# A change to a kernel

A Trainium2 kernel in raw Bass. Each change is traced through the code before it is run; then its result is given, and at the end why.

## The inputs

From the reference program:

~~~python
kernel_name = 'mk_adaln_d2_jaxref_r8_9b8a67'
~~~

The reference program's inputs, by name, type and shape:

~~~text
L0_attn_x: float32 [1, 2048, 128]
L0_attn_A_log: float32 [256, 16]
L0_attn_W_in: float32 [128, 512]
L0_attn_b_in: float32 [512]
L0_attn_conv_w: float32 [256, 1, 3]
L0_attn_conv_b: float32 [256]
L0_attn_W_x: float32 [256, 96]
L0_attn_W_dt: float32 [64, 256]
L0_attn_b_dt: float32 [256]
L0_attn_W_out: float32 [256, 128]
L0_attn_b_out: float32 [128]
L0_ffn_Wg: float32 [8, 128]
L0_ffn_W1: float32 [8, 352, 128]
L0_ffn_W2: float32 [8, 128, 352]
L0_ffn_W3: float32 [8, 352, 128]
L0_c: float32 [1, 128]
L0_wmod: float32 [128, 768]
L1_attn_Wq: float32 [128, 1024]
L1_attn_Wk: float32 [128, 1024]
L1_attn_Wv: float32 [128, 1024]
L1_attn_Wo: float32 [1024, 128]
L1_attn_bo: float32 [128]
L1_attn_P: float32 [32, 64]
L1_ffn_router_w: float32 [8, 128]
L1_ffn_router_b: float32 [8]
L1_ffn_w_gate: float32 [8, 256, 128]
L1_ffn_w_up: float32 [8, 256, 128]
L1_ffn_w_down: float32 [8, 128, 256]
L1_c: float32 [1, 128]
L1_wmod: float32 [128, 768]
~~~

## The kernel

This version passes the check below. Parts that the changes do not touch are left out, as marked.

~~~python
import math
from contextlib import ExitStack
# ... lines 3 to 8 stand in the diff
AX = mybir.AxisListType
ds = bass.ds
P = 128
T = 2048
CH = 512
NC = T // CH
TPC = CH // P
NT = T // P
# ... lines 17 to 21 left out
NE = 8
H0 = 352
H1 = 256
# ... lines 25 to 29 left out
DN = DH ** -0.25
RATIO = M ** -0.5
def hidden_tiles(width):
    return [(j, min(P, width - j)) for j in range(0, width, P)]
def build(nc, a, out):
    top = ExitStack()
    with top:
        def sb(name, shape, dt=F32, on=top):
            return on.enter_context(nc.sbuf_tensor(name, shape, dt))
        def sem(name):
            return top.enter_context(nc.semaphore(name))
# ... lines 41 to 46 stand in the diff
        mean_w = sb("mean_w", [P, P])
        ones = sb("ones", [P, P])
        ln_eps = sb("ln_eps", [P, 1])
# ... lines 50 to 52 left out
        mod = sb("mod", [P, 2, 6])
        hot = sb("hot", [96, 32])
        gtmp = sb("gtmp", [P, 2, 2, 2])
        wg = sb("wg", [P, 2, NE])
# ... lines 57 to 66 stand in the diff
                sq = sb(f"sq_{tag}", [P, T], on=ctx)
                mean_ready = sem(f"mean_ready_{tag}")
                centred = sem(f"centred_{tag}")
                squared = sem(f"squared_{tag}")
                var_ready = sem(f"var_ready_{tag}")
# ... lines 72 to 77 stand in the diff
                    for c in range(NC):
                        pe.matmul(PS[:, c * CH:(c + 1) * CH], mean_w[:], x[:, c * CH:(c + 1) * CH],
                                  start=True, stop=True).then_inc(mean_ready, 1)
                    for c in range(NC):
                        pe.wait_ge(squared, c + 1)
                        pe.matmul(PS[:, (NC + c) * CH:(NC + c + 1) * CH], mean_w[:], sq[:, c * CH:(c + 1) * CH],
                                  start=True, stop=True).then_inc(var_ready, 1)
                @block.vector
                def _(dve):
                    for c in range(NC):
                        dve.wait_ge(mean_ready, c + 1)
                        dve.tensor_tensor(xc[:, c * CH:(c + 1) * CH], x[:, c * CH:(c + 1) * CH], PS[:, c * CH:(c + 1) * CH],
                                          ALU.subtract).then_inc(centred, 1)
                    for c in range(NC):
# ... lines 92 to 97 stand in the diff
                        act.wait_ge(centred, c + 1)
                        act.activation(sq[:, c * CH:(c + 1) * CH], xc[:, c * CH:(c + 1) * CH],
                                       ACT.Square).then_inc(squared, 1)
# ... lines 101 to 104 left out
                    for c in range(NC):
                        act.wait_ge(log_ready, c + 1)
                        act.activation(sq[:, c * CH:(c + 1) * CH], sq[:, c * CH:(c + 1) * CH], ACT.Exp,
                                       scale=-0.5).then_inc(rstd_ready, 1)
                    for c in range(NC):
# ... lines 110 to 117 stand in the diff
                pr = sb(f"pr_{tag}", [P, NT, NE], on=ctx)
                eq = sb(f"eq_{tag}", [P, NT, NE], on=ctx)
                oh = sb(f"oh_{tag}", [P, 2, NT, NE], on=ctx)
# ... lines 121 to 123 left out
                cwt = sb(f"cwt_{tag}", [NE, T], on=ctx)
                mid = sb(f"mid_{tag}", [NE, T], BF16, on=ctx)
                logits_ready = sem(f"logits_ready_{tag}")
                shifted = sem(f"shifted_{tag}")
                exp_ready = sem(f"exp_ready_{tag}")
                chain = sem(f"route_step_{tag}")
# ... lines 130 to 135 stand in the diff
                    for t in range(NT):
                        mm = pe.matmul(PS[:, t * NE:(t + 1) * NE], h[:, t * P:(t + 1) * P], wg[:, layer, :],
                                       start=True, stop=True, skip_group_check=True)
                    mm.then_inc(logits_ready, 1)
                    pe.wait_ge(cw_ready, 1)
                    for t in range(NT):
                        mm = pe.transpose(PS[0:NE, (CH + t * P):(CH + (t + 1) * P)], eq[:, t, :], ident[:])
                    mm.then_inc(cwt_psum, 1)
                @block.gpsimd
                def _(pool):
                    for e in range(NE):
# ... lines 147 to 156 stand in the diff
                    def wide(v):
                        return v.unsqueeze(2).broadcast_to([P, NT, NE])
# ... lines 159 to 164 left out
                    if with_bias:
                        step(dve.tensor_tensor(lg[:], psl, rb[:].unsqueeze(1).broadcast_to([P, NT, NE]), ALU.add))
                    else:
                        step(dve.tensor_copy(lg[:], psl))
                    step(dve.tensor_reduce(st[:, 0, :], lg[:], axis=AX.X, op=ALU.max))
                    dve.tensor_tensor(lg[:], lg[:], wide(st[:, 0, :]), ALU.subtract).then_inc(shifted, 1)
                    dve.wait_ge(exp_ready, 1)
                    step(dve.tensor_reduce(st[:, 1, :], pr[:], axis=AX.X, op=ALU.add))
                    step(dve.reciprocal(st[:, 2, :], st[:, 1, :]))
                    step(dve.tensor_tensor(pr[:], pr[:], wide(st[:, 2, :]), ALU.mult))
                    dve.wait_ge(order_ready, 2)
                    left = pr
                    for k in range(2):
                        step(dve.tensor_reduce(st[:, 3 + k, :], left[:], axis=AX.X, op=ALU.max))
                        step(dve.tensor_tensor(eq[:], left[:], wide(st[:, 3 + k, :]), ALU.is_equal))
                        step(dve.tensor_tensor(eq[:], eq[:], order[:].unsqueeze(1).broadcast_to([P, NT, NE]),
                                               ALU.mult))
                        step(dve.tensor_reduce(st[:, 5, :], eq[:], axis=AX.X, op=ALU.max))
                        step(dve.tensor_tensor(oh[:, k], eq[:], wide(st[:, 5, :]), ALU.is_equal))
                        if k == 0:
                            step(dve.scalar_tensor_tensor(rest[:], oh[:, 0], -2.0, pr[:], ALU.mult, ALU.add))
                            left = rest
                    step(dve.scalar_tensor_tensor(st[:, 6, :], st[:, 3, :], den_eps, st[:, 4, :], ALU.add, ALU.add))
                    step(dve.reciprocal(st[:, 7, :], st[:, 6, :]))
                    step(dve.tensor_tensor(oh[:, 0], oh[:, 0], oh[:, 1], ALU.add))
                    step(dve.tensor_tensor(oh[:, 0], oh[:, 0], pr[:], ALU.mult))
                    dve.tensor_tensor(eq[:], oh[:, 0], wide(st[:, 7, :]), ALU.mult).then_inc(cw_ready, 1)
                    dve.wait_ge(cwt_psum, 1)
                    step(dve.tensor_copy(cwt[:], PS[0:NE, CH:CH + T]))
                    step(dve.tensor_copy(cw_split[0:NE, :], cwt[:]))
                    step(dve.tensor_tensor(cwt[:], cwt[:], cw_split[0:NE, :], ALU.subtract))
# ... lines 196 to 212 stand in the diff
                spread_ready = sem(f"spread_ready_{tag}")
                silu_ready = sem(f"silu_ready_{tag}")
# ... lines 215 to 237 stand in the diff
                                pe.matmul(bank(BW), sel[:, e, :], cw_split[:, ds(c * CH, CH)],
# ... lines 239 to 265 stand in the diff
                    with pool.Fori(0, NC) as c:
                        for i, (e, j, o, m) in enumerate(tiles):
                            pool.wait_ge(silu_ready, c * NI + (RG + i + 1))
                            if j == 0:
                                pool.wait_ge(cwb_ready, c * NE + (e + 2))
                            pool.wait_ge(hid_ready, c * NI + i + (RU - RH + 1))
                            pool.tensor_tensor(sw[0:m, i % RH, :], sg[0:m, i % RH, :], cwb[0:m, e % RW, :],
                                               ALU.mult).then_inc(weighed, 1)
                @block.vector
# ... lines 275 to 291 stand in the diff
        conv_w = sb("conv_w", [P, HV, KW], on=ab)
        conv_b = sb("conv_b", [P, HV], on=ab)
# ... lines 294 to 313 left out
        blk = ExitStack()
        with blk:
            block = blk.enter_context(nc.Block())
            @block.sync
            def _(sp):
                for dst, src in small_loads:
                    sp.dma_start(dst, src).then_inc(s_load, 16)
            @block.gpsimd
            def _(pool):
                pool.memset(ident[:], 0.0).then_inc(s_const, 1)
                pool.memset(ones[:], 1.0).then_inc(s_const, 1)
                pool.memset(mean_w[:], 1.0 / P).then_inc(s_const, 1)
                pool.memset(ln_eps[:], LN_EPS).then_inc(s_const, 1)
                pool.memset(hot[:], 0.0).then_inc(s_const, 1)
                pool.wait_ge(s_const, 5)
                pool.affine_select(out=ident[:], in_=ident[:], compare_op=ALU.not_equal, fill=1.0,
                                   base=0, pattern=[[-1, P]], channel_multiplier=1).then_inc(s_const, 1)
                for g in range(3):
                    pool.affine_select(out=hot[:], in_=hot[:], compare_op=ALU.not_equal, fill=1.0,
                                       base=-32 * g, pattern=[[-1, 32]], channel_multiplier=1).then_inc(s_const, 1)
                    pool.wait_ge(s_const, 7 + g)
            @block.scalar
            def _(act):
                act.wait_ge(s_load, n_small)
                act.activation(cvec[:], cvec[:], ACT.Silu).then_inc(s_silu_c, 1)
                act.activation(a_neg[:], a_neg[:], ACT.Exp).then_inc(s_silu_c, 1)
            @block.tensor
            def _(pe):
                pe.wait_ge(s_silu_c, 1)
                for l in range(2):
                    for k in range(6):
                        mm = pe.matmul(PS[:, 6 * l + k:6 * l + k + 1], wmod[:, l, k * P:(k + 1) * P],
                                       cvec[:, l:l + 1], start=True, stop=True, skip_group_check=True)
                mm.then_inc(s_mod, 1)
            @block.vector
            def _(dve):
                dve.wait_ge(s_mod, 1)
                dve.tensor_copy(mod[:], PS[:, 0:12].rearrange("p (l k) -> p l k", l=2)).then_inc(s_gate, 1)
                dve.wait_ge(s_gate, 1)
                gates = mod[:, :, 2:6:3]
                dve.scalar_tensor_tensor(gtmp[:, 0], gates, -1.0, gates, ALU.mult, ALU.max).then_inc(s_gate, 1)
                dve.tensor_scalar(gtmp[:, 1], gates, 0.0, 2.0, ALU.is_ge, ALU.mult).then_inc(s_gate, 1)
                dve.wait_ge(s_gate, 3)
                dve.tensor_scalar(gtmp[:, 1], gtmp[:, 1], -1.0, None, ALU.add).then_inc(s_gate, 1)
                dve.wait_ge(s_gate, 4)
                dve.scalar_tensor_tensor(gates, gtmp[:, 0], 0.25, gtmp[:, 1], ALU.max, ALU.mult).then_inc(s_gate, 1)
                dve.tensor_scalar(mod[:, :, 1:6:3], mod[:, :, 1:6:3], 1.0, None, ALU.add).then_inc(s_gate, 1)
                dve.wait_ge(s_gate, 6)
                dve.tensor_tensor(ga_b[:], mod[:, 0, 2:3], b_out[:], ALU.mult).then_inc(s_setup, 1)
                dve.wait_ge(s_silu_c, 2)
                dve.tensor_scalar(a_neg[:], a_neg[:], -1.0, None, ALU.mult).then_inc(s_setup, 1)
# ... lines 365 to 372 left out
        def scan_inputs():
            ctx = ExitStack()
            with ctx:
# ... lines 376 to 400 left out
                def _(pool):
                    pool.memset(ur[:, :, 0:KW - 1], 0.0).then_inc(pad_ready, 1)
# ... lines 403 to 426 left out
                def _(act):
# ... lines 428 to 432 left out
                    with act.Fori(0, NC) as c:
# ... lines 434 to 441 left out
                        for j in range(HV):
                            act.wait_ge(conv_ready, c * HV + (j + 1))
                            act.activation(u[:, j, ds(c * CH, CH)], cv[:, j, :], ACT.Silu).then_inc(u_ready, 1)
                        act.wait_ge(xp_ready, c + 1)
                        act.activation(dt[:, ds(c * CH, CH)], bank(4)[0:RK], ACT.Copy).then_inc(xp_read, 1)
                        act.activation(bc[:, ds(c * CH, CH)], bank(4)[RK:RK + 2 * NS], ACT.Copy).then_inc(xp_read, 1)
# ... lines 448 to 458 left out
                def _(dve):
                    dve.sem_inc(v_max, HV)
                    dve.wait_ge(pad_ready, 1)
                    with dve.Fori(0, NC) as c:
                        for j in range(HV):
                            dve.wait_ge(ur_ready, c * HV + (HV + j + 1))
                            dve.tensor_scalar(taps[:, j, :], ur[:, j, ds(c * CH, CH)], conv_w[:, j, 0:1],
                                              conv_b[:, j:j + 1], ALU.mult, ALU.add).then_inc(conv_step, 1)
                            dve.wait_ge(conv_step, c * 2 * HV + (2 * j + 1))
                            dve.scalar_tensor_tensor(taps[:, j, :], ur[:, j, ds(c * CH + 1, CH)],
                                                     conv_w[:, j, 1:2], taps[:, j, :],
                                                     ALU.mult, ALU.add).then_inc(conv_step, 1)
                            dve.wait_ge(conv_step, c * 2 * HV + (2 * j + 2))
                            dve.wait_ge(u_ready, c * HV + (j + 1))
                            dve.scalar_tensor_tensor(cv[:, j, :], ur[:, j, ds(c * CH + 2, CH)], conv_w[:, j, 2:3],
                                                     taps[:, j, :], ALU.mult, ALU.add).then_inc(conv_ready, 1)
# ... lines 475 to 478 left out
                    dve.tensor_tensor(bc[:], bc[:], bc_split[0:2 * NS, :], ALU.subtract).then_inc(split_step, 1)
# ... lines 480 to 484 left out
                    with dve.Fori(0, NC) as c:
                        for j in range(HV):
                            dve.wait_ge(v_abs, c * HV + (HV + j + 1))
                            dve.tensor_scalar(vmax[:, j, ds(c * CH, CH)], bank(5 + j), b_dt[:, j:j + 1], 0.0,
                                              ALU.add, ALU.max).then_inc(v_max, 1)
                    dve.wait_ge(v_max, HV * NC + HV)
                    for j in range(HV):
                        dve.wait_ge(soft_ln, j + 1)
                        dve.tensor_tensor(delta[:, j, :], delta[:, j, :], vmax[:, j, :], ALU.add).then_inc(delta_ready, 1)
                        dve.wait_ge(delta_ready, j + 1)
                        dve.tensor_tensor(u[:, j, :], u[:, j, :], delta[:, j, :], ALU.mult)
        def scan():
            ctx = ExitStack()
            with ctx:
                RB, RC, RP = 2, 4, 4
                LAG = 3
# ... lines 501 to 526 left out
                def _(pe):
# ... lines 528 to 543 left out
                    def chunk(c, follows):
                        for n in range(NS):
                            pe.wait_ge(db_ready, c * NS + (n + 1))
                            pe.matmul(bank(B_BANK + n % RB), sel[:, n, :], bc_split[:, ds(c * CH, CH)],
                                      start=True, stop=True).then_inc(b_spread, 1)
                            pe.wait_ge(cs_ready, c * NS + (n + 1))
                            pe.matmul(bank(C_BANK + n % RB), sel[:, NS + n, :], bc_split[:, ds(c * CH, CH)],
                                      start=True, stop=True).then_inc(c_spread, 1)
                            if n == LAG and follows:
                                project(c - 1)
                            if n >= LAG:
                                add_y(c, n - LAG)
                            elif follows:
                                add_y(c - 1, NS - LAG + n)
# ... lines 558 to 564 left out
                def _(act):
                    act.sem_inc(cs_ready, RB)
                    act.sem_inc(ob_ready, 1)
                    def project_out(c):
                        act.wait_ge(x_added, c + 1)
                        act.wait_ge(o_ready, c + 1)
                        act.activation(ob[:], bank(O_BANK), ACT.Identity, bias=ga_b[:],
                                       scale=mod[:, 0, 2:3]).then_inc(ob_ready, 1)
                    def chunk(c, follows):
                        if follows:
                            act.wait_ge(da_ready, c * NS * HV)
                        act.activation(dl[:], delta[:, :, ds(c * CH, CH)], ACT.Copy).then_inc(dl_ready, 1)
                        act.wait_ge(dl_ready, c + 1)
                        for n in range(NS):
                            act.wait_ge(st_ready, (c * NS + n) * HV + HV)
                            for j in range(HV):
                                act.activation(da[:, n % RB, j, :], dl[:, j, :], ACT.Exp,
                                               scale=a_neg[:, j, n:n + 1]).then_inc(da_ready, 1)
                            act.wait_ge(c_spread, c * NS + (n + 1))
                            act.wait_ge(prod_ready, c * NS + (n + NS - RC + 1))
                            act.activation(cs[:, n % RC, :],
                                           bank(C_BANK + n % RB), ACT.Copy).then_inc(cs_ready, 1)
# ... lines 587 to 593 left out
                def _(pool):
                    for n in range(NS):
                        i = pool.memset(st[:, n, :, CH - 1:CH], 0.0)
                    i.then_inc(st_zero, 1)
                    pool.sem_inc(prod_ready, NS)
                    with pool.Fori(0, NC) as c:
                        for n in range(NS):
                            pool.wait_ge(st_ready, (c * NS + (n + RB)) * HV + HV)
                            pool.wait_ge(cs_ready, c * NS + (RB + n + 1))
                            pool.wait_ge(y_added, c * NS + (n + 1))
                            pool.tensor_tensor(prod[:, n % RP], st[:, n],
                                               cs[:, n % RC, :].unsqueeze(1).broadcast_to([P, HV, CH]),
                                               ALU.mult).then_inc(prod_ready, 1)
                @block.vector
                def _(dve):
# ... lines 609 to 613 left out
                    def gate_y(c):
                        dve.wait_ge(y_added, c * NS + (RP + NS))
                        dve.tensor_tensor(yg[:], bank(Y_BANK, 2).rearrange("p (j t) -> p j t", j=HV),
                                          rg[:, :, ds(c * CH, CH)], ALU.mult).then_inc(yg_ready, 1)
                    def add_x(c):
                        dve.wait_ge(ob_ready, c + 2)
                        dve.tensor_tensor(x[:, ds(c * CH, CH)], x[:, ds(c * CH, CH)], ob[:],
                                          ALU.add).then_inc(x_added, 1)
                    def chunk(c, follows):
                        for n in range(NS):
                            dve.wait_ge(b_spread, c * NS + (n + 1))
                            dve.wait_ge(st_ready, (c * NS + n) * HV + HV)
                            dve.tensor_tensor(db[:, n % RB], u[:, :, ds(c * CH, CH)],
                                              bank(B_BANK + n % RB).unsqueeze(1).broadcast_to([P, HV, CH]),
                                              ALU.mult).then_inc(db_ready, 1)
                            dve.wait_ge(db_ready, c * NS + (RB + n + 1))
                            dve.wait_ge(prod_ready, c * NS + (n + 1))
                            for j in range(HV):
                                dve.wait_ge(da_ready, (c * NS + n) * HV + (j + 1))
                                dve.tensor_tensor_scan(st[:, n, j, :], da[:, n % RB, j, :], db[:, n % RB, j, :],
                                                       initial=st[:, n, j, CH - 1:CH],
                                                       op0=ALU.mult, op1=ALU.add).then_inc(st_ready, 1)
                            if n == YG_AT and follows:
                                gate_y(c - 1)
                            if n == X_AT and follows:
                                add_x(c - 1)
                    chunk(0, False)
                    with dve.Fori(1, NC) as c:
                        chunk(c, True)
                    gate_y(NC - 1)
                    add_x(NC - 1)
        scan_inputs()
# ... lines 646 to 678 stand in the diff
        wv = sb("wv", [P, NH * DH], on=tb)
        wo = sb("wo", [P, NP, P], on=tb)
# ... lines 681 to 688 left out
        attn_loads = [(wq[:], a["wq"]), (wk[:], a["wk"]), (wv[:], a["wv"]), (bo[:], a["bo"]),
                      (wo[:], a["wo"].rearrange("(j p) d -> p j d", p=P)),
                      (wqt[:], a["wqt"].rearrange("(j p) d -> p j d", p=P)),
                      (wkt[:], a["wkt"].rearrange("(j p) d -> p j d", p=P)),
                      (pt2[0:DH, 0:M], a["pt"]), (pt2[DH:P, M:2 * M], a["pt"])]
        zero_ready = sem("zero_ready")
        feat_w_ready = sem("feat_w_ready")
        ld = ExitStack()
        with ld:
            block = ld.enter_context(nc.Block())
            @block.sync
            def _(sp):
# ... lines 701 to 709 stand in the diff
                pool.memset(pair_ones[:], 0.0).then_inc(zero_ready, 1)
                pool.wait_ge(zero_ready, 2)
                pool.memset(pair_ones[0:DH, 0:1], 1.0)
                pool.memset(pair_ones[DH:P, 1:2], 1.0)
            @block.tensor
            def _(pe):
                pe.wait_ge(s_wa, 16 * len(attn_loads))
                for b, wt in enumerate((wqt, wkt)):
                    for p in range(NP):
                        mm = pe.matmul(PS[:, b * CH + p * 2 * M:b * CH + (p + 1) * 2 * M], wt[:, p, :], pt2[:],
                                       start=True, stop=True, skip_group_check=True)
                    mm.then_inc(feat_w_ready, 1)
            @block.scalar
            def _(act):
                for b, w in enumerate((wqp, wkp)):
                    act.wait_ge(feat_w_ready, b + 1)
                    act.activation(w[:], bank(b), ACT.Copy, scale=DN)
            @block.vector
            def _(dve):
                dve.wait_ge(s_wa, 16 * len(attn_loads))
                dve.tensor_tensor(ga_bo[:], mod[:, 1, 2:3], bo[:], ALU.mult)
        layernorm("a1", 1, 0, 1)
        fb = ExitStack()
# ... lines 733 to 740 left out
        def features():
            ctx = ExitStack()
            with ctx:
# ... lines 744 to 764 left out
                def _(dve):
                    dve.sem_inc(k_read, 2)
                    dve.sem_inc(q_shift, 2)
                    with dve.Fori(0, NC) as c:
                        dve.wait_ge(dd_ready, c * TPC + 1)
                        dve.tensor_copy(hs[:], h[:, ds(c * CH, CH)]).then_inc(hs_ready, 1)
                        for t in range(TPC):
# ... lines 772 to 775 left out
                            dve.tensor_tensor(fk[:, ds(c * TPC + t, 1), :].rearrange("p a (h m) -> p (a h) m", m=M),
                                              heads(bank(2 + r)), wide_m(dg[:, r, 0, :]),
                                              ALU.subtract).then_inc(k_read, 1)
# ... lines 779 to 781 left out
                            dve.tensor_tensor(bq[:, r, :], mq[:, r, :], dg[:, r, 1, :], ALU.add).then_inc(q_bias, 1)
                            dve.wait_ge(q_bias, c * TPC + (t + 1))
                            dve.tensor_tensor(fq[:, ds(c * TPC + t, 1), :].rearrange("p a (h m) -> p (a h) m", m=M),
                                              heads(bank(4 + r)), wide_m(bq[:, r, :]),
                                              ALU.subtract).then_inc(q_shift, 1)
                @block.tensor
                def _(pe):
                    pe.sem_inc(dd_ready, 1)
                    with pe.Fori(0, NC) as c:
# ... lines 791 to 798 left out
                        for t in range(TPC):
                            r = t % 2
                            tok = slice(t * P, (t + 1) * P)
# ... lines 802 to 814 left out
                            pe.matmul(bank(4 + r), hs[:, tok], wqp[:], start=True, stop=True).then_inc(dd_ready, 1)
                @block.scalar
                def _(act):
# ... lines 818 to 820 left out
                    with act.Fori(0, NC) as c:
                        for i in range(OPS):
                            act.wait_ge(proj_ready, c * OPS + (i + 1))
                            act.activation(sq[:, i // NP, i % NP, :], bank(i % 2), ACT.Square,
                                           scale=DN * math.sqrt(0.5)).then_inc(sq_ready, 1)
                        for t in range(TPC):
# ... lines 827 to 829 left out
                            act.activation(dg[:, r].rearrange("p s h -> p (s h)"),
                                           PS[:, 6 * CH:6 * CH + 2 * NH],
                                           ACT.Copy).then_inc(dg_read, 1)
                            act.wait_ge(hx_psum, c * TPC + (t + 1))
                            act.activation(hx[:, ds(c * TPC + t, 1), :].rearrange("p a d -> p (a d)"),
                                           PS[:, 7 * CH:7 * CH + P],
                                           ACT.Copy).then_inc(hx_ready, 1)
                    with act.Fori(0, NT) as t:
                        act.wait_ge(q_shift, t + 3)
                        q = fq[:, ds(t, 1), :].rearrange("p a f -> p (a f)")
                        act.activation(q, q, ACT.Exp).then_inc(q_exp, 1)
                @block.gpsimd
                def _(pool):
                    for t in range(NT):
                        pool.wait_ge(q_exp, t + 1)
                        pool.tensor_scalar(fq[:, t, :], fq[:, t, :], FEAT_EPS, RATIO, ALU.add, ALU.mult)
        def context():
            ctx = ExitStack()
            with ctx:
# ... lines 849 to 867 left out
                def _(pool):
                    pool.memset(ctxt[:], 0.0).then_inc(ctxt_zero, 1)
                @block.vector
                def _(dve):
# ... lines 872 to 875 left out
                    dve.tensor_scalar(km[:, 2:3], PS[:, CH:CH + 1], -1.0, None, ALU.mult).then_inc(kneg, 1)
                    with dve.Fori(0, NT) as t:
                        dve.wait_ge(k_exp, t + 1)
                        k = fk[:, ds(t, 1), :].rearrange("p a f -> p (a f)")
                        dve.tensor_scalar(k, k, FEAT_EPS, RATIO, ALU.add, ALU.mult).then_inc(fk_ready, 1)
# ... lines 881 to 892 left out
                def _(act):
                    act.wait_ge(kneg, 1)
                    with act.Fori(0, NT) as t:
                        k = fk[:, ds(t, 1), :].rearrange("p a f -> p (a f)")
                        act.activation(k, k, ACT.Exp, bias=km[:, 2:3]).then_inc(k_exp, 1)
                    act.wait_ge(gt_psum, 1)
                    act.activation(gt[:], bank(2), ACT.Copy).then_inc(gt_ready, 1)
                    act.wait_ge(cwo_psum, 1)
                    act.activation(cwo[:].rearrange("p g d -> p (g d)"), bank(5), ACT.Copy)
# ... lines 902 to 925 left out
        def attend():
            ctx = ExitStack()
            with ctx:
# ... lines 929 to 944 left out
                def _(pool):
                    pool.sem_inc(qk_ready, 2)
                    with pool.Fori(0, NC) as c:
                        for t in range(TPC):
                            q = fq[:, ds(c * TPC + t, 1), :].rearrange("p a f -> p (a f)")
                            pool.wait_ge(qs_ready, c * TPC + (t + 1))
                            pool.tensor_tensor(qk[:, t % 2, :], q, ksum[:], ALU.mult).then_inc(qk_ready, 1)
                @block.vector
                def _(dve):
                    dve.sem_inc(qs_ready, 2)
                    dve.sem_inc(x1_added, 1)
                    with dve.Fori(0, NC) as c:
                        for t in range(TPC):
                            r = t % 2
                            dve.wait_ge(qk_ready, c * TPC + (t + 3))
                            dve.tensor_reduce(den[:, r, 0, :], heads(qk[:, r, :]), axis=AX.X,
                                              op=ALU.add).then_inc(den_step, 1)
# ... lines 962 to 965 left out
                            dve.tensor_tensor(heads(qs[:, r, :]),
                                              fq[:, ds(c * TPC + t, 1), :].rearrange("p a (h m) -> p (a h) m", m=M),
                                              wide_m(den[:, r, 1, :]), ALU.mult).then_inc(qs_ready, 1)
                        dve.wait_ge(ob1_ready, c + 2)
                        dve.tensor_tensor(x[:, ds(c * CH, CH)], x[:, ds(c * CH, CH)], ob[:],
                                          ALU.add).then_inc(x1_added, 1)
                @block.tensor
                def _(pe):
                    pe.sem_inc(qt_psum, 2)
                    with pe.Fori(0, NC) as c:
# ... lines 976 to 989 left out
                def _(act):
                    act.sem_inc(qt_ready, 2)
                    act.sem_inc(ob1_ready, 1)
                    with act.Fori(0, NC) as c:
                        for t in range(TPC):
                            r = t % 2
                            act.wait_ge(qt_psum, c * TPC + (t + 3))
                            act.activation(qt[:, :, t * P:(t + 1) * P],
                                           bank(r).rearrange("p (g t) -> p g t", g=G), ACT.Copy).then_inc(qt_ready, 1)
                        act.wait_ge(o1_ready, c + 1)
                        act.wait_ge(x1_added, c + 1)
                        act.activation(ob[:], bank(2), ACT.Identity, bias=ga_bo[:],
                                       scale=mod[:, 1, 2:3]).then_inc(ob1_ready, 1)
        features()
        context()
# ... lines 1005 to 1013 stand in the diff
        with fin:
            block = fin.enter_context(nc.Block())
            @block.sync
            def _(sp):
                sp.dma_start(out, x[:]).then_inc(s_out, 16)
                sp.wait_ge(s_out, 16)
def kernel(**inputs):
# ... lines 1021 to 1025 left out
    def cols(v, n):
        return lay(np.reshape(v, (n, P)).T)
    i = {k: np.asarray(v) for k, v in inputs.items()}
    arrays = {
        "x": lay(i["L0_attn_x"][0].T),
        "c": lay(np.concatenate([i["L0_c"], i["L1_c"]], axis=0).T),
# ... lines 1032 to 1040 left out
        "wg": lay(np.stack([i["L0_ffn_Wg"].T, i["L1_ffn_router_w"].T], axis=1)),
        "router_b": i["L1_ffn_router_b"],
        "w1_0": lay(i["L0_ffn_W1"].transpose(2, 0, 1).reshape(P, NE * H0)),
        "w3_0": lay(i["L0_ffn_W3"].transpose(2, 0, 1).reshape(P, NE * H0)),
        "w2_0": lay(i["L0_ffn_W2"].transpose(0, 2, 1)),
        "wq": i["L1_attn_Wq"], "wk": i["L1_attn_Wk"], "wv": i["L1_attn_Wv"], "wo": i["L1_attn_Wo"],
        "wqt": lay(i["L1_attn_Wq"].T), "wkt": lay(i["L1_attn_Wk"].T),
        "bo": cols(i["L1_attn_bo"], 1), "pt": lay(i["L1_attn_P"].T),
        "w1_1": lay(i["L1_ffn_w_gate"].transpose(2, 0, 1).reshape(P, NE * H1)),
        "w3_1": lay(i["L1_ffn_w_up"].transpose(2, 0, 1).reshape(P, NE * H1)),
# ... lines 1051 to 1060 left out
~~~

## The check

Each version is built for the chip and then run in the instruction-level simulator with its race detector on. The run must end, and the outputs must be finite and agree with the reference within bounds. A version can fail by a data race, a semaphore race, a deadlock, NaN or inf, wrong values, a read of memory that it has not written, or a refusal by the build. The simulator fills memory that was never written with NaN and refuses most reads of bytes that still belong to an earlier tile.

## Change 1, to the kernel above

~~~diff
--- before.py
+++ after.py
@@ -3,6 +3,7 @@
 import concourse.bass as bass
 from concourse import mybir
 F32 = mybir.dt.float32
+F32R = mybir.dt.float32r
 BF16 = mybir.dt.bfloat16
 ALU = mybir.AluOpType
 ACT = mybir.ActivationFunctionType
@@ -41,6 +42,10 @@
         PS = top.enter_context(nc.psum_tensor("PS", [P, 8 * CH], F32))
         def bank(b, n=1):
             return PS[:, b * CH:(b + n) * CH]
+        def product(pe, into, w, v, start=True, stop=True):
+            pe.matmul(into, w[0], v[0], start=start, stop=False)
+            pe.matmul(into, w[0], v[1], start=False, stop=False)
+            return pe.matmul(into, w[1], v[0], start=False, stop=stop)
         x = sb("x", [P, T])
         h = sb("h", [P, T])
         ident = sb("ident", [P, P])
@@ -57,10 +62,11 @@
         rb = sb("rb", [P, NE])
         cw_split = sb("cw_split", [96, T], BF16)
         s_load = sem("s_load")
-        s_w0 = sem("s_w0")
-        s_w1 = sem("s_w1")
+        s_w0 = [sem(f"s_w0_{k}") for k in range(3)]
+        s_w1 = [sem(f"s_w1_{k}") for k in range(3)]
+        s_pad0 = sem("s_pad0")
         s_wa = sem("s_wa")
-        def layernorm(tag, layer, shift_col, scale_col):
+        def layernorm(tag, layer, shift_col, scale_col, parts=None):
             ctx = ExitStack()
             with ctx:
                 xc = sb(f"xc_{tag}", [P, T], on=ctx)
@@ -72,6 +78,8 @@
                 log_ready = sem(f"log_ready_{tag}")
                 rstd_ready = sem(f"rstd_ready_{tag}")
                 normed = sem(f"normed_{tag}")
+                h_ready = sem(f"h_ready_{tag}")
+                h_high = sem(f"h_high_{tag}")
                 block = ctx.enter_context(nc.Block())
                 @block.tensor
                 def _(pe):
@@ -92,6 +100,12 @@
                         dve.wait_ge(rstd_ready, c + 1)
                         dve.tensor_tensor(xc[:, c * CH:(c + 1) * CH], xc[:, c * CH:(c + 1) * CH], sq[:, c * CH:(c + 1) * CH],
                                           ALU.mult).then_inc(normed, 1)
+                    for c in range(NC if parts else 0):
+                        tok = slice(c * CH, (c + 1) * CH)
+                        dve.wait_ge(h_ready, c + 1)
+                        dve.tensor_copy(parts[:, 0, tok], h[:, tok]).then_inc(h_high, 1)
+                        dve.wait_ge(h_high, c + 1)
+                        dve.tensor_tensor(parts[:, 1, tok], h[:, tok], parts[:, 0, tok].bitcast(F32), ALU.subtract)
                 @block.scalar
                 def _(act):
                     for c in range(NC):
@@ -110,8 +124,8 @@
                         act.wait_ge(normed, c + 1)
                         act.activation(h[:, c * CH:(c + 1) * CH], xc[:, c * CH:(c + 1) * CH], ACT.Identity,
                                        bias=mod[:, layer, shift_col:shift_col + 1],
-                                       scale=mod[:, layer, scale_col:scale_col + 1])
-        def route(tag, layer, den_eps, with_bias):
+                                       scale=mod[:, layer, scale_col:scale_col + 1]).then_inc(h_ready, 1)
+        def route(tag, layer, den_eps, with_bias, cuts):
             ctx = ExitStack()
             with ctx:
                 lg = sb(f"lg_{tag}", [P, NT, NE], on=ctx)
@@ -130,6 +144,7 @@
                 cw_ready = sem(f"cw_ready_{tag}")
                 cwt_psum = sem(f"cwt_psum_{tag}")
                 order_ready = sem(f"order_ready_{tag}")
+                high_ready = sem(f"high_ready_{tag}")
                 block = ctx.enter_context(nc.Block())
                 @block.tensor
                 def _(pe):
@@ -147,10 +162,17 @@
                         i = pool.memset(order[:, e:e + 1], float(NE - e))
                     i.then_inc(order_ready, 1)
                     pool.memset(cw_split[:], 0.0).then_inc(order_ready, 1)
+                    for k, (whole, high, low, _) in enumerate(cuts):
+                        pool.wait_ge(high_ready, k + 1)
+                        pool.tensor_tensor(low, whole, high.bitcast(F32), ALU.subtract)
                 @block.scalar
                 def _(act):
-                    act.wait_ge(shifted, 1)
-                    act.activation(pr[:], lg[:], ACT.Exp).then_inc(exp_ready, 1)
+                    for k, (whole, high, _, n) in enumerate(cuts):
+                        if k == 3:
+                            act.wait_ge(shifted, 1)
+                            act.activation(pr[:], lg[:], ACT.Exp).then_inc(exp_ready, 1)
+                        act.wait_ge(*n)
+                        act.activation(high, whole, ACT.Copy).then_inc(high_ready, 1)
                 @block.vector
                 def _(dve):
                     steps = [0]
@@ -196,17 +218,19 @@
                     step(dve.tensor_copy(mid[:], cwt[:]))
                     step(dve.tensor_copy(cw_split[32:32 + NE, :], mid[:]))
                     step(dve.tensor_tensor(cw_split[64:64 + NE, :], cwt[:], mid[:], ALU.subtract))
-        def experts(tag, width, wgate, wup, wdown, gate_col, layer, weights_sem, weights_count):
+        def experts(tag, width, wgate, wup, wdown, hp, gate_col, layer):
             ctx = ExitStack()
             with ctx:
                 tiles = [(e, j, o, m) for e in range(NE) for j, (o, m) in enumerate(hidden_tiles(width))]
                 NI = len(tiles)
                 NJ = NI // NE
-                LAG = 2
+                HIGH_LAG, LOW_LAG, DOWN_LAG = 1, 2, 4
                 RG, RU, RH, RW = 2, 4, 4, 2
                 sg = sb(f"sg_{tag}", [P, RH, CH], on=ctx)
                 sw = sb(f"sw_{tag}", [P, RH, CH], on=ctx)
                 hid = sb(f"hid_{tag}", [P, RH, CH], on=ctx)
+                hid_high = sb(f"hid_high_{tag}", [P, RH, CH], F32R, on=ctx)
+                hid_low = sb(f"hid_low_{tag}", [P, RH, CH], F32R, on=ctx)
                 cwb = sb(f"cwb_{tag}", [P, RW, CH], on=ctx)
                 gate_ready = sem(f"gate_ready_{tag}")
                 up_ready = sem(f"up_ready_{tag}")
@@ -215,23 +239,30 @@
                 cwb_ready = sem(f"cwb_ready_{tag}")
                 weighed = sem(f"weighed_{tag}")
                 hid_ready = sem(f"hid_ready_{tag}")
+                high_ready = sem(f"hid_high_ready_{tag}")
+                low_ready = sem(f"hid_low_ready_{tag}")
                 down_done = sem(f"down_done_{tag}")
                 added = sem(f"added_{tag}")
                 block = ctx.enter_context(nc.Block())
                 BW, BO = RG + RU, RG + RU + 1
+                def lagging(i, lag, c, follows, what):
+                    if i >= lag:
+                        what(c, i - lag)
+                    elif follows:
+                        what(c - 1, NI + i - lag)
                 @block.tensor
                 def _(pe):
-                    pe.wait_ge(weights_sem, weights_count)
                     pe.sem_inc(down_done, RH)
-                    with pe.Fori(0, NC) as c:
-                        hc = h[:, ds(c * CH, CH)]
-                        def down(i):
-                            e, j, o, m = tiles[i]
-                            pe.wait_ge(hid_ready, c * NI + (RU + i + 1))
-                            if i == 0:
-                                pe.wait_ge(added, c + 1)
-                            pe.matmul(bank(BO), wdown[0:m, e * NJ + j, :], hid[0:m, i % RH, :],
-                                      start=(i == 0), stop=(i == NI - 1)).then_inc(down_done, 1)
+                    def down(c, i):
+                        e, j, o, m = tiles[i]
+                        pe.wait_ge(low_ready, c * NI + (i + 1))
+                        if i == 0:
+                            pe.wait_ge(added, c + 1)
+                        product(pe, bank(BO), [w[0:m, e * NJ + j, :] for w in wdown],
+                                [v[0:m, i % RH, :] for v in (hid_high, hid_low)],
+                                start=(i == 0), stop=(i == NI - 1)).then_inc(down_done, 1)
+                    def chunk(c, follows):
+                        hc = [hp[:, k, ds(c * CH, CH)] for k in range(2)]
                         for i, (e, j, o, m) in enumerate(tiles):
                             if j == 0:
                                 pe.wait_ge(cwb_ready, c * NE + e + 1)
@@ -239,27 +270,41 @@
                                           start=True, stop=True).then_inc(spread_ready, 1)
                             w0 = e * width + o
                             pe.wait_ge(silu_ready, c * NI + i + 1)
-                            pe.matmul(bank(i % RG)[0:m], wgate[:, w0:w0 + m], hc,
-                                      start=True, stop=True).then_inc(gate_ready, 1)
+                            product(pe, bank(i % RG)[0:m], [w[:, w0:w0 + m] for w in wgate],
+                                    hc).then_inc(gate_ready, 1)
                             pe.wait_ge(hid_ready, c * NI + i + 1)
-                            pe.matmul(bank(RG + i % RU)[0:m], wup[:, w0:w0 + m], hc,
-                                      start=True, stop=True).then_inc(up_ready, 1)
-                            if i >= LAG:
-                                down(i - LAG)
-                        for i in range(NI - LAG, NI):
-                            down(i)
+                            product(pe, bank(RG + i % RU)[0:m], [w[:, w0:w0 + m] for w in wup],
+                                    hc).then_inc(up_ready, 1)
+                            lagging(i, DOWN_LAG, c, follows, down)
+                    chunk(0, False)
+                    with pe.Fori(1, NC) as c:
+                        chunk(c, True)
+                    for i in range(NI - DOWN_LAG, NI):
+                        down(NC - 1, i)
                 @block.scalar
                 def _(act):
                     act.sem_inc(silu_ready, RG)
                     act.sem_inc(cwb_ready, 1)
-                    with act.Fori(0, NC) as c:
+                    def high(c, i):
+                        m = tiles[i][3]
+                        act.wait_ge(hid_ready, c * NI + (RU + i + 1))
+                        act.wait_ge(down_done, c * NI + (i + 1))
+                        act.activation(hid_high[0:m, i % RH, :], hid[0:m, i % RH, :], ACT.Copy).then_inc(high_ready, 1)
+                    def chunk(c, follows):
                         for i, (e, j, o, m) in enumerate(tiles):
                             act.wait_ge(gate_ready, c * NI + i + 1)
                             act.wait_ge(weighed, c * NI + i + 1)
                             act.activation(sg[0:m, i % RH, :], bank(i % RG)[0:m], ACT.Silu).then_inc(silu_ready, 1)
                             if j == 0:
                                 act.wait_ge(spread_ready, c * NE + e + 1)
+                                act.wait_ge(weighed, c * NI + (RH + i - NJ))
                                 act.activation(cwb[:, e % RW, :], bank(BW), ACT.Copy).then_inc(cwb_ready, 1)
+                            lagging(i, HIGH_LAG, c, follows, high)
+                    chunk(0, False)
+                    with act.Fori(1, NC) as c:
+                        chunk(c, True)
+                    for i in range(NI - HIGH_LAG, NI):
+                        high(NC - 1, i)
                 @block.gpsimd
                 def _(pool):
                     pool.sem_inc(weighed, RH)
@@ -275,17 +320,33 @@
                 def _(dve):
                     dve.sem_inc(hid_ready, RU)
                     dve.sem_inc(added, 1)
-                    with dve.Fori(0, NC) as c:
-                        for i, (e, j, o, m) in enumerate(tiles):
-                            dve.wait_ge(up_ready, c * NI + i + 1)
-                            dve.wait_ge(weighed, c * NI + (RH + i + 1))
-                            dve.wait_ge(down_done, c * NI + i + 1)
-                            dve.tensor_tensor(hid[0:m, i % RH, :], sw[0:m, i % RH, :],
-                                              bank(RG + i % RU)[0:m], ALU.mult).then_inc(hid_ready, 1)
+                    def low(c, i):
+                        m = tiles[i][3]
+                        dve.wait_ge(high_ready, c * NI + (i + 1))
+                        dve.tensor_tensor(hid_low[0:m, i % RH, :], hid[0:m, i % RH, :],
+                                          hid_high[0:m, i % RH, :].bitcast(F32), ALU.subtract).then_inc(low_ready, 1)
+                    def add(c):
                         dve.wait_ge(down_done, c * NI + (RH + NI))
                         xc = x[:, ds(c * CH, CH)]
                         dve.scalar_tensor_tensor(xc, bank(BO), mod[:, layer, gate_col:gate_col + 1], xc,
                                                  ALU.mult, ALU.add).then_inc(added, 1)
+                    def chunk(c, follows):
+                        for i, (e, j, o, m) in enumerate(tiles):
+                            dve.wait_ge(up_ready, c * NI + i + 1)
+                            dve.wait_ge(weighed, c * NI + (RH + i + 1))
+                            if follows or i >= RH:
+                                dve.wait_ge(low_ready, c * NI + (i + 1 - RH))
+                            dve.tensor_tensor(hid[0:m, i % RH, :], sw[0:m, i % RH, :],
+                                              bank(RG + i % RU)[0:m], ALU.mult).then_inc(hid_ready, 1)
+                            lagging(i, LOW_LAG, c, follows, low)
+                            if i == DOWN_LAG and follows:
+                                add(c - 1)
+                    chunk(0, False)
+                    with dve.Fori(1, NC) as c:
+                        chunk(c, True)
+                    for i in range(NI - LOW_LAG, NI):
+                        low(NC - 1, i)
+                    add(NC - 1)
         ab = ExitStack()
         w_in = sb("w_in", [P, 2 * DI], on=ab)
         b_in = sb("b_in", [P, 2 * HV], on=ab)
@@ -646,33 +707,49 @@
         scan()
         sc.close()
         ab.close()
+        def expert_weights(on, layer, width):
+            nj = len(hidden_tiles(width))
+            whole = [sb(f"w{k}_{layer}", [P, NE * width], on=on) for k in (1, 3)]
+            whole.append(sb(f"w2_{layer}", [P, NE * nj, P], on=on))
+            high = [sb(f"{w.name}_high", list(w.shape), F32R, on=on) for w in whole]
+            low = [sb(f"{w.name}_low", list(w.shape), F32R, on=on) for w in whole]
+            return nj, whole, high, low
+        def expert_pieces(nj, whole, high, low, width, loaded):
+            cuts = []
+            for e in range(0, NE, 2):
+                for k, unit in enumerate((width, width, nj)):
+                    span = slice(e * unit, (e + 2) * unit)
+                    cuts.append((whole[k][:, span], high[k][:, span], low[k][:, span], loaded(e, k)))
+            return cuts
         eb = ExitStack()
-        w1_0 = sb("w1_0", [P, NE * H0], on=eb)
-        w3_0 = sb("w3_0", [P, NE * H0], on=eb)
-        nj0 = len(hidden_tiles(H0))
-        w2_0 = sb("w2_0", [P, NE * nj0, P], on=eb)
+        nj0, whole0, high0, low0 = expert_weights(eb, 0, H0)
+        hp0 = sb("hp0", [P, 2, T], F32R, on=eb)
         full = (H0 // P) * P
         ld = ExitStack()
         with ld:
             block = ld.enter_context(nc.Block())
+            @block.gpsimd
+            def _(pool):
+                for e in range(NE):
+                    i = pool.memset(whole0[2][H0 - full:P, (e + 1) * nj0 - 1, :], 0.0)
+                i.then_inc(s_pad0, 1)
             @block.sync
             def _(sp):
-                sp.dma_start(w1_0[:], a["w1_0"]).then_inc(s_w0, 16)
-                sp.dma_start(w3_0[:], a["w3_0"]).then_inc(s_w0, 16)
-                for e in range(NE):
-                    sp.dma_start(w2_0[:, e * nj0:(e + 1) * nj0 - 1, :],
-                                 a["w2_0"][e, 0:full, :].rearrange("(j p) d -> p j d", p=P)).then_inc(s_w0, 16)
-                    sp.dma_start(w2_0[0:H0 - full, (e + 1) * nj0 - 1, :],
-                                 a["w2_0"][e, full:H0, :]).then_inc(s_w0, 16)
-        layernorm("f0", 0, 3, 4)
-        route("f0", 0, 1e-20, False)
-        experts("f0", H0, w1_0, w3_0, w2_0, 5, 0, s_w0, 16 * (2 + 2 * NE))
+                for e in range(0, NE, 2):
+                    span = slice(e * H0, (e + 2) * H0)
+                    sp.dma_start(whole0[0][:, span], a["w1_0"][:, span]).then_inc(s_w0[0], 16)
+                    sp.dma_start(whole0[1][:, span], a["w3_0"][:, span]).then_inc(s_w0[1], 16)
+                    for f in (e, e + 1):
+                        sp.dma_start(whole0[2][:, f * nj0:(f + 1) * nj0 - 1, :],
+                                     a["w2_0"][f, 0:full, :].rearrange("(j p) d -> p j d", p=P)
+                                     ).then_inc(s_w0[2], 16)
+                        sp.dma_start(whole0[2][0:H0 - full, (f + 1) * nj0 - 1, :],
+                                     a["w2_0"][f, full:H0, :]).then_inc(s_w0[2], 16)
+        layernorm("f0", 0, 3, 4, hp0)
+        route("f0", 0, 1e-20, False, expert_pieces(
+            nj0, whole0, high0, low0, H0, lambda e, k: (s_w0[k], 16 * (e // 2 + 1) * (4 if k == 2 else 1))))
+        experts("f0", H0, *[(high0[k], low0[k]) for k in range(3)], hp0, 5, 0)
         eb.close()
-        wb = ExitStack()
-        w1_1 = sb("w1_1", [P, NE * H1], on=wb)
-        w3_1 = sb("w3_1", [P, NE * H1], on=wb)
-        nj1 = H1 // P
-        w2_1 = sb("w2_1", [P, NE * nj1, P], on=wb)
         tb = ExitStack()
         wq = sb("wq", [P, NH * DH], on=tb)
         wk = sb("wk", [P, NH * DH], on=tb)
@@ -701,9 +778,6 @@
                 sp.wait_ge(zero_ready, 1)
                 for dst, src in attn_loads:
                     sp.dma_start(dst, src).then_inc(s_wa, 16)
-                sp.dma_start(w1_1[:], a["w1_1"]).then_inc(s_w1, 16)
-                sp.dma_start(w3_1[:], a["w3_1"]).then_inc(s_w1, 16)
-                sp.dma_start(w2_1[:], a["w2_1"].rearrange("(j p) d -> p j d", p=P)).then_inc(s_w1, 16)
             @block.gpsimd
             def _(pool):
                 pool.memset(pt2[:], 0.0).then_inc(zero_ready, 1)
@@ -1005,9 +1079,20 @@
         attend()
         fb.close()
         tb.close()
-        layernorm("f1", 1, 3, 4)
-        route("f1", 1, 1e-9, True)
-        experts("f1", H1, w1_1, w3_1, w2_1, 5, 1, s_w1, 16 * 3)
+        wb = ExitStack()
+        nj1, whole1, high1, low1 = expert_weights(wb, 1, H1)
+        hp1 = sb("hp1", [P, 2, T], F32R, on=wb)
+        ld = ExitStack()
+        with ld:
+            block = ld.enter_context(nc.Block())
+            @block.sync
+            def _(sp):
+                sp.dma_start(whole1[0][:], a["w1_1"]).then_inc(s_w1[0], 16)
+                sp.dma_start(whole1[1][:], a["w3_1"]).then_inc(s_w1[1], 16)
+                sp.dma_start(whole1[2][:], a["w2_1"].rearrange("(j p) d -> p j d", p=P)).then_inc(s_w1[2], 16)
+        layernorm("f1", 1, 3, 4, hp1)
+        route("f1", 1, 1e-9, True, expert_pieces(nj1, whole1, high1, low1, H1, lambda e, k: (s_w1[k], 16)))
+        experts("f1", H1, *[(high1[k], low1[k]) for k in range(3)], hp1, 5, 1)
         wb.close()
         s_out = sem("s_out")
         fin = ExitStack()
~~~

### Trace

1. The hunks, in order.
- `F32R` is added, and `product` issues three matmuls per product into one bank.
- `s_w0` and `s_w1` become three semaphores each; `s_pad0` is new.
- `layernorm` gains `parts`, `h_ready`, `h_high` and a VectorE split of `h` into `parts[:, 0]` and `parts[:, 1]`.
- `route` gains `cuts`: ScalarE copies `whole` to `high`, GpSimd writes `low`; the Exp moves to `k == 3`.
- `experts` gains `hid_high`, `hid_low`, `high_ready`, `low_ready` and lags 1, 2, 4. Chunk 0 is peeled, the wait on `weights_sem` goes, and a `weighed` wait guards `cwb`.
- Layer 0 weights become whole, high and low, plus `hp0`, with a pad memset and loads per expert pair.
- Layer 1 weights move to their own load block after `attend`, with `hp1`.

2. Space for layer 0, in bytes per partition. `hidden_tiles(352)` gives widths 128, 128, 96, so `nj0` = 3. `w1_0` and `w3_0` take 8·352·4 = 11264 each and `w2_0` takes 24·128·4 = 12288, together 34816. Three copies make 104448, and `hp0` adds 16384. `x`, `h` and `cw_split` take 20480. In `experts`, five buffers of 8192 and `cwb` at 4096 make 45056. The printed total is 186368, about 182 KiB, plus small constants. The Trainium skill, "SBUF — State Buffer", gives about 208 KiB usable. Lines 50 to 52 are left out, so the sum is not complete; the printed part leaves over 20 KiB. Layer 1 is smaller: 3·24576 + 16384.

3. The pad memset. `H0 - full` = 352 − 256 = 96, so it writes partitions 96 to 127 of columns 2, 5, …, 23. The DMAs write partitions 0 to 95 of those columns and all partitions of the others, so the bytes are disjoint. Nothing waits on `s_pad0`. The first reader is ScalarE in `route`, two blocks later. That read rests on the block boundary, just as `route` reads `h` from the `layernorm` block with no wait. Every byte of `whole0[2]` has a writer.

4. The split in `layernorm`. `h_ready` reaches c + 1 on the Identity activation of chunk c, and VectorE waits for it. The subtract waits on `h_high` before it reads `parts[:, 0, tok]`. With `parts=None` the range is 0, and `h_ready` is raised with no waiter. `if parts` tests the truth of a tensor handle, and VectorE writes a float32r output; the Trainium skill does not say how either is treated at build. This point stays open.

5. The layer 0 loads. The sync queue issues them with no wait between them. `s_w0[0]` gets four DMAs of 16 (e = 0, 2, 4, 6), `s_w0[1]` gets four, and `s_w0[2]` gets sixteen. The waits come from `16 * (e // 2 + 1) * (4 if k == 2 else 1)`:
- e = 0: 16, 16, 64
- e = 2: 32, 32, 128
- e = 4: 48, 48, 192
- e = 6: 64, 64, 256

Only the last row equals the full totals. The passing code waited once, for `16 * (2 + 2 * NE)` = 288, which was its full total.

6. Does `act.wait_ge(s_w0[0], 16)` mean that `whole0[0][:, 0:704]` has landed? The Trainium skill, "DMA: Bandwidth & Descriptors", states that completion is not FIFO per issuing engine. It adds that with two DMAs in flight on one semaphore, the later one's early increments can fill the count, so each in-flight slot needs its own semaphore. Here all four `w1_0` DMAs can be in flight together. On `s_w0[2]` the 64 can be made up from any of sixteen DMAs of two shapes, 128 and 96 partitions. The same page says that a DMA's strongly ordered increment lands after earlier writes of that SDMA engine only; a count of 16 can still be summed from fast engines across later DMAs.

7. Does anything else settle those DMAs before `route`? The load block has no `sp.wait_ge`, and `layernorm` never names `s_w0`. The passing code carried `weights_sem` across two block boundaries into `experts`, and the final block waits on `s_out` itself, so DMA completion is signalled through semaphores in this kernel. No printed line waits for 64, 64 or 256 before the cuts for e = 0. The first ScalarE instruction of `route("f0")` is therefore the wait for 16 on a semaphore with four unordered increments of 16. Different increments can meet it, and the copy behind it reads `whole0[0][:, 0:704]`. The wait comes before the read, so the semaphore fault is met first.

8. The rest of `route`. There are 12 cuts, so `k == 3` occurs and Exp runs once. `shifted` comes from VectorE after `logits_ready` and does not depend on ScalarE. `order_ready` is raised before GpSimd's first `high_ready` wait. GpSimd's read of `whole` follows `high_ready` ≥ k + 1. No cycle forms. For layer 1 each `s_w1[k]` has one DMA and a wait for 16, which is exact.

9. `experts`, NI = 24, NJ = 3. `down_done` starts at 4, `hid_ready` at 4, `weighed` at 4.
- `high(0, 0)` waits for `hid_ready` ≥ 5, the first product, and `down_done` ≥ 1, already met. `high(0, 4)` needs `down_done` ≥ 5, which is `down(0, 0)`, the last reader of slot 0.
- `low(0, 4)` follows `high(0, 4)`, so `hid_low` slot 0 is free as well.
- `hid` at i = 4 waits for `low_ready` ≥ 1, after both readers of slot 0. At c = 1, i = 0 it waits for 21, tile 20, slot 0.
- `down(0, 0)` is issued at TensorE's i = 4 and needs `low(0, 0)`, issued at VectorE's i = 2. No cycle.
- At c = 1, `down(0, 23)` is issued at i = 3. `add(0)` at VectorE's i = 4 waits for 28. `down(1, 0)` at TensorE's i = 4, after `up_ready` of that tile, waits for `added` ≥ 2, which `add(0)` gives. VectorE's `low(1, 2)` before it needs `high(1, 2)` and `down_done` ≥ 27, which is `down(0, 22)`, already issued.
- The tail: `high(3, 23)`, `low(3, 22..23)`, `down(3, 20..23)`, then `add(3)` at 100 = 4 + 96.
- `cwb` at e = 2, i = 6 waits for `weighed` ≥ 7, tiles 0 to 2, the readers of slot 0.

The removed `weights_sem` wait is replaced by the boundary after `route`, whose engines write `high` and `low`. The pipeline closes.

10. Weighing. The pipeline, the pad and the printed space sum hold. The build's handling of float32r operands is an unprinted risk. The printed fault is the partial count on `s_w0[k]` in `route("f0")`, present in the code on every schedule and reached before `experts`. The forecast is a semaphore race there, with a data race on `whole0` as the second reading.

Verdict before the run: it fails with a semaphore race (chance of passing: 17 in 100).

### Result

The version failed with a semaphore race.

~~~text
SemaphoreRace: Activation (I-2130) waits for semaphore $101 s_w0_0 >= 16, which can be met by SP (I-1922) (incremented it to 16) and also by SP (I-1940) (incremented it to 64): on hardware the wait may pass after either.
~~~

## Trying a fix

Steps 5 to 7 found it: Activation's wait for 16 on `s_w0_0` is met by SP's first `w1_0` load (I-1922, to 16) or last (I-1940, to 64). Only full totals, 64, 64 and 256, identify landed data; waiting for them needs no further semaphores.

~~~diff
--- before.py
+++ after.py
@@ -748,5 +748,5 @@
         layernorm("f0", 0, 3, 4, hp0)
         route("f0", 0, 1e-20, False, expert_pieces(
-            nj0, whole0, high0, low0, H0, lambda e, k: (s_w0[k], 16 * (e // 2 + 1) * (4 if k == 2 else 1))))
+            nj0, whole0, high0, low0, H0, lambda e, k: (s_w0[k], 16 * (NE // 2) * (4 if k == 2 else 1))))
         experts("f0", H0, *[(high0[k], low0[k]) for k in range(3)], hp0, 5, 0)
         eb.close()
~~~

Every layer 0 cut now waits for 64, 64 or 256: four, four and sixteen loads at 16 each. No increment is left uncounted, so the partial-count fault closes on all three semaphores. Space and semaphore totals do not change, and layer 1 has one load per semaphore. No load waits on `route`, so no cycle forms. The later float32r products and the lags in `experts` may hide a second fault, but their counts close. Chance of passing: 80 in 100.

The patched version passed the check.

The pass confirms the full totals in the simulator; the patched version was not run on a chip. It cures the fault but adds more order than needed: the first cut now waits for the `w1_0` load of e = 6, so no cut can overlap a later load of its matrix. "Only full totals" holds for these shared semaphores with no wait between the loads; a semaphore per pair and matrix, if the kernel has enough semaphores left, would also identify landed data and keep that overlap.

## Why change 1 failed

The rule is in the Trainium skill, "DMA: Bandwidth & Descriptors": completion is not FIFO per issuing engine, and early increments of a later DMA on a shared semaphore can fill the count. A chip is exposed to the same fault; whether the `layernorm` time in between hides it is not run. The kernel before the change also shared `s_w0`, but waited for its full `16 * (2 + 2 * NE)` = 288.

The trace in hindsight. One count in step 7 is false: for layer 0 the passing code carried `weights_sem` across three block boundaries into `experts`, those after the load, `layernorm` and `route` blocks, not two. The argument does not depend on it. Steps 5 to 7 decided the case.

The failing run reached the simulator, which settles the doubts of steps 2 and 4: the build accepted the space, `if parts` and the float32r outputs. Step 2 rested on left-out lines, and step 3 on the block boundary. The patched version changes one line and leaves the pad memset and the pipeline of step 9 as they were, so its pass backs those steps, in the simulator only. The second reading, a data race on `whole0`, would come from the same partial waits, and the patched version has none of them.

To carry over. When one load is split into pieces so that a consumer can start early, check that each wait counts every increment on that semaphore, except those ordered after the wait or after the increments that it counts. A running count over unordered DMAs on one semaphore does not say which piece has landed. One way to keep the early start is to give each piece its own semaphore and wait for that piece's full count.
